# A change to a kernel

A Trainium2 kernel in raw Bass. Each change is traced through the code before it is run; then its result is given, and at the end why.

## The inputs

The reference program's inputs, by name, type and shape:

~~~text
L0_attn_inputs: float32 [8, 512, 256]
L0_attn_W_qkv: float32 [256, 4096]
L0_attn_W_out: float32 [2048, 256]
L0_ffn_alpha: float32 []
L0_ffn_w_gate: float32 [256, 8]
L0_ffn_b_gate: float32 [8]
L0_ffn_W1m: float32 [256, 1024]
L0_ffn_b1m: float32 [1024]
L0_ffn_W2m: float32 [1024, 256]
L0_ffn_b2m: float32 [256]
L0_ffn_W1e: float32 [8, 256, 1024]
L0_ffn_b1e: float32 [8, 1024]
L0_ffn_W2e: float32 [8, 1024, 256]
L0_ffn_b2e: float32 [8, 256]
L1_attn_W_write: float32 [256, 256]
L1_attn_W_read: float32 [256, 256]
L1_attn_decay: float32 [4]
L1_attn_log_alpha: float32 [4]
L1_ffn_g1: float32 [256]
L1_ffn_g2: float32 [256]
L1_ffn_wq: float32 [256, 256]
L1_ffn_wk: float32 [256, 64]
L1_ffn_wv: float32 [256, 64]
L1_ffn_wo: float32 [256, 256]
L1_ffn_gate: float32 [256, 4]
L1_ffn_w1: float32 [4, 256, 768]
L1_ffn_w2: float32 [4, 768, 256]
L1_ffn_w3: float32 [4, 256, 768]
~~~

## The kernel

This version passes the check below. Parts that the changes do not touch are left out, as marked.

~~~python
from contextlib import ExitStack
import concourse.bass as bass
import numpy as np
from concourse import mybir
F32 = mybir.dt.float32
F32R = mybir.dt.float32r
U32 = mybir.dt.uint32
ALU = mybir.AluOpType
ACT = mybir.ActivationFunctionType
AX = mybir.AxisListType
ds = bass.ds
P = 128
B, S, D = 8, 512, 256
KT = D // P
TT = S // P
# ... lines 16 to 18 left out
KVH = 16
HD = 64
def hold(ctx, nc, spent=None):
# ... lines 22 to 25 left out
    def sem(name):
        held = ctx.enter_context(nc.semaphore(name))
        if spent is not None:
            spent.append(held)
        return held
    return sb, ps, sem
def wait_alone(engine, semaphore, value, ticks):
    engine.wait_ge(semaphore, value)
    engine.sem_inc(ticks, 1)
# ... lines 35 to 41 left out
def layernorm_phase(nc, x_dram, ident, xh, xl, xsum, acc, w_gate, b_gate, alpha, row_sb, coef_sb, spent):
    XR = 3
    with ExitStack() as ctx:
        sb, ps, sem = hold(ctx, nc, spent)
# ... lines 46 to 57 left out
        at = sb("gt_at", [B, 8], U32)
# ... lines 59 to 95 left out
        def _(pool):
            pool.memset(ident[:], 0.0).then_inc(id_done, 1)
            pool.wait_ge(id_done, 1)
            pool.affine_select(out=ident[:], in_=ident[:], compare_op=ALU.not_equal, fill=1.0, base=0,
# ... lines 100 to 108 left out
        def _(dve):
# ... lines 110 to 132 left out
            count = [0]
            def link(ins):
                count[0] += 1
                ins.then_inc(chain, 1)
                dve.wait_ge(chain, count[0])
# ... lines 138 to 194 left out
        def _(pe):
            pe.wait_ge(id_done, 2)
            for n in range(B):
# ... lines 198 to 201 left out
                for k in range(KT):
                    for i in range(TT):
                        ins = pe.transpose(xT_ps[n % 3][k][:, P * i:P * i + P], x_in[n % XR][:, i, P * k:P * k + P], ident[:])
# ... lines 205 to 210 left out
def network_phase(nc, x_dram, w1_all, w2_all, b1_all, b2_all, ident, rows, coef, w1_early, w2_early, early_loaded,
                  xh_dram, xl_dram, acc, x1_dram, spent):
    R = B * NF
    with ExitStack() as ctx:
        sb, ps, sem = hold(ctx, nc)
# ... lines 216 to 253 left out
        pool_ticks, sp_ticks = sem("nw_pool_ticks"), sem("nw_sp_ticks")
# ... lines 255 to 258 left out
        def _(sp):
# ... lines 260 to 288 left out
            with sp.Fori(0, B // 2) as pair:
                for bp in range(2):
                    b = pair * 2 + bp
                    for f in range(NF):
                        r = pair * (2 * NF) + (bp * NF + f)
                        par = (NF * bp + f) % 2
                        wait_alone(sp, w_low, r * MT + MT, sp_ticks)
                        load_weights((r + 2) % R, par)
                        wait_alone(sp, gelued, r * MT + 1, sp_ticks)
                        wait_alone(sp, b_sum, r + 1, sp_ticks)
                        load_biases((r + 1) % R, 1 - par)
                        if f == 0:
                            wait_alone(sp, added, b * 2 + 2, sp_ticks)
                            sp.dma_start(x1_view[ds((b + (B - 1)) % B, 1)].rearrange("b p i d -> p (b i) d"), x_nat[:])\
                                .then_inc(stored, 16)
                        if f == 1:
                            wait_alone(sp, stored, b * 16 + 16, sp_ticks)
                            load_nat(b)
                    wait_alone(sp, hid_ready, b * (NF * MT) + NF * MT, sp_ticks)
# ... lines 308 to 316 left out
        def pieces(par, m):
            c = slice(m * P, m * P + P)
# ... lines 319 to 321 left out
        def _(pool):
            def split_high(count, par, m):
                for raw, high, _ in pieces(par, m):
                    ins = pool.tensor_scalar(high, raw, 1.0, 1.0, ALU.mult, ALU.mult)
                ins.then_inc(w_high, 1)
            pool.wait_ge(early_loaded, 32)
            for m in range(LEAD):
                if m == MT // 2:
                    pool.wait_ge(raw_loaded[0], 48)
                raw, high, low = pieces(0, m)[1]
                pool.tensor_scalar(high, raw, 1.0, 1.0, ALU.mult, ALU.mult).then_inc(w2_first, 1)
                if m < LEAD // 2:
                    pool.wait_ge(w2_first, m + 1)
                    pool.tensor_tensor(low, raw, high.bitcast(F32), ALU.subtract).then_inc(w2_rest, 1)
# ... lines 336 to 338 left out
            with pool.Fori(0, B // 2) as pair:
                for bp in range(2):
                    for f in range(NF):
                        r = pair * (2 * NF) + (bp * NF + f)
                        par = (bp * NF + f) % 2
                        for m in range(MT):
                            U = r * MT + m
                            if m == MT - LEAD:
                                wait_alone(pool, raw_loaded[1 - par],
                                           (pair * NF + (bp * NF + f + 1) // 2) * 48 + 48, pool_ticks)
                                wait_alone(pool, unit_done, r * MT + SLOTS, pool_ticks)
                            split_high(U + (LEAD + 1), par if m < MT - LEAD else 1 - par, (m + LEAD) % MT)
        @block.scalar
        def _(act):
# ... lines 353 to 358 left out
            for m in range(LEAD):
                raw, high, _ = pieces(0, m)[0]
                act.activation(high, raw, ACT.Copy).then_inc(w1_first, 1)
            with act.Fori(0, B // 2) as pair:
# ... lines 363 to 384 left out
        def _(dve):
            def first_low(m, which, count):
                dve.wait_ge(count, m + 1)
                raw, high, low = pieces(0, m)[which]
                return dve.tensor_tensor(low, raw, high.bitcast(F32), ALU.subtract)
# ... lines 390 to 394 left out
            def split_low(count, par, m):
                dve.wait_ge(w_high, count)
                for raw, high, low in pieces(par, m):
                    ins = dve.tensor_tensor(low, raw, high.bitcast(F32), ALU.subtract)
                ins.then_inc(w_low, 1)
            def mix(b, b_before):
                dve.wait_ge(gated, b + 1)
                for k in range(KT):
                    ins = dve.tensor_tensor(zT[:, k, :], zT[:, k, :], acc[:, k, ds(b_before * S, S)], ALU.mult)
# ... lines 404 to 415 left out
            with dve.Fori(0, B // 2) as pair:
# ... lines 417 to 451 left out
        def _(pe):
            pe.sem_inc(unit_done, SLOTS)
            def hidden_sums(U, pair, c):
# ... lines 455 to 459 left out
                w = slice(m * P, m * P + P)
# ... lines 461 to 465 left out
            def output_sums(U, c):
# ... lines 467 to 473 left out
                for k in range(KT):
                    w = slice(k * P, k * P + P)
# ... lines 476 to 480 left out
            def turn(b, half):
# ... lines 482 to 485 left out
                for i in range(2):
                    for k in range(KT):
                        at = (2 * half + i) * P
                        ins = pe.transpose(z_ps[:, i * D + k * P:i * D + k * P + P], zT[:, k, at:at + P], ident[:])
# ... lines 490 to 492 left out
            with pe.Fori(0, B // 2) as pair:
# ... lines 494 to 501 left out
def head_attention_phase(nc, w_heads, wo_heads, slopes, ident, xh, xl, acc, xh_dram, xl_dram, row_sb, coef_sb,
                         rows_dram, coef_dram, rows, coef, w1_all, w2_all, w1_early, w2_early, early_loaded, spent):
    with ExitStack() as ctx:
        sb, ps, sem = hold(ctx, nc, spent)
        rel = sb("at_rel", [P, S])
        slope_sb = sb("at_slope", [P, 2 * KVH])
        bias = sb("at_bias", [P, 2, S])
        w_raw = [sb(f"at_w_raw{i}", [P, KT, 256]) for i in range(2)]
        wo_raw = [sb(f"at_wo_raw{i}", [P, D]) for i in range(2)]
        wh, wl = (sb(f"at_w{x}", [P, KT, 256], F32R) for x in "hl")
        woh, wol = (sb(f"at_wo{x}", [P, D], F32R) for x in "hl")
        qst = [sb(f"at_q{i}", [P, 2, S], F32R) for i in range(2)]
        k_twice = [sb(f"at_k_twice{i}", [P, 2, S], F32R) for i in range(2)]
        vT = sb("at_vT", [P, S])
        v = [sb(f"at_v{i}", [P, TT, HD]) for i in range(2)]
# ... lines 517 to 526 left out
        m_ps = [ps(f"at_m_ps{i}") for i in range(3)]
# ... lines 528 to 534 left out
        w_split = sem("at_w_split")
        wo_split = sem("at_wo_split")
        w_chain = sem("at_w_chain")
        scaled = sem("at_scaled")
        proj = sem("at_proj")
        scored = sem("at_scored")
        turned = sem("at_turned")
        summed = sem("at_summed")
        q_high = sem("at_q_high")
        k_high = sem("at_k_high")
        vT_out = sem("at_vT_out")
        exped = sem("at_exped")
        o_high = sem("at_o_high")
        odd_out = sem("at_odd_out")
        even_out = sem("at_even_out")
        biased = sem("at_biased")
        masked = sem("at_masked")
        recips = sem("at_recips")
# ... lines 553 to 558 stand in the diff
            return (j + TT - 1) % TT
        def turned_half(half):
            return t_ps[half][:].rearrange("p (h k q) -> p h k q", h=2, q=HD)
        def turned_at(j):
            qt = block_of(j)
            return slice(qt % 2 if qt < 2 else 0, (qt % 2 if qt < 2 else 0) + qt + 1)
        def score_at(j):
# ... lines 566 to 576 stand in the diff
        @block.sync
        def _(sp):
            sp.dma_start(slope_sb[:], slopes).then_inc(slope_loaded, 16)
            for i in range(2):
                sp.dma_start(w_raw[i][:], w_heads[i]).then_inc(w_loaded[i], 16)
                sp.dma_start(wo_raw[i][:], wo_heads[i]).then_inc(w_loaded[i], 16)
            def copy_k(count, par):
                sp.wait_ge(proj_out, count)
                sp.dma_start(k_twice[par][HD:P, :, :].bitcast(F32), k_twice[par][0:HD, :, :].bitcast(F32))\
                    .then_inc(k_copied[par], 16)
            sp.dma_start(rows_dram, row_sb[:]).then_inc(gate_out, 16)
            sp.dma_start(coef_dram, coef_sb[:]).then_inc(gate_out, 16)
# ... lines 589 to 592 left out
            sp.dma_start(coef[:], coef_dram.rearrange("(a b) f -> a (b f)", a=1).broadcast_to([P, B * NF]))\
                .then_inc(gate_back, 16)
            sp.wait_ge(gate_back, 32)
            row = sp.value_load(rows[0:1, 0:1], min_val=0, max_val=E0)
            sp.dma_start(w1_early[:], w1_all[ds(row, 1)].rearrange("e (k p) h -> p (e k) h", p=P)).then_inc(early_loaded, 16)
            sp.dma_start(w2_early[:], w2_all[ds(row, 1), 0:HID // 2].rearrange("e (m p) d -> p (e m) d", p=P))\
                .then_inc(early_loaded, 16)
            with sp.Fori(0, KVH // 2) as jj:
                for jp in range(2):
                    j = jj * 2 + jp
                    with sp.Fori(0, PAIRS) as pair:
                        for par in range(2):
# ... lines 605 to 611 stand in the diff
                    sp.dma_start(wo_raw[jp][:], wo_heads[ds((j + 2) % KVH, 1)].rearrange("a p n -> p (a n)"))\
                        .then_inc(w_loaded[jp], 16)
            sp.wait_ge(early_loaded, 32)
            sp.wait_ge(spilled, 32 * B)
            for i in range(2):
                sp.wait_ge(w_loaded[i], 32 * (KVH // 2 + 1))
                sp.wait_ge(k_copied[i], 16 * (KVH * B // 2 + 1))
        @block.gpsimd
        def _(pool):
            pool.iota(rel[:], [[-1, S]], base=S - P, channel_multiplier=1,
                      allow_small_or_imprecise_dtypes=True).then_inc(consts, 1)
            pool.wait_ge(consts, 1)
            pool.affine_select(out=rel[:], in_=rel[:], compare_op=ALU.is_ge, fill=BIG, base=S - P,
                               pattern=[[-1, S]], channel_multiplier=1).then_inc(consts, 1)
            def split(hi, lo, raw, n):
                pool.tensor_scalar(hi, raw, 1.0, 1.0, ALU.mult, ALU.mult).then_inc(w_chain, 1)
                pool.wait_ge(w_chain, n + 1)
                return pool.tensor_tensor(lo, raw, hi.bitcast(F32), ALU.subtract)
            def scale(t, j):
                wait_alone(pool, recips, t * TT + (j + 1), pool_ticks)
                for u in (2 * j, 2 * j + 1):
                    p = p_sb[:, u, 0:(block_of(j) + 1) * P]
                    pool.tensor_scalar(p, p, recip[:, u:u + 1], 1.0, ALU.mult, ALU.mult).then_inc(scaled, 1)
            def body(t):
# ... lines 636 to 643 stand in the diff
                for jp in range(2):
                    j = jj * 2 + jp
# ... lines 646 to 659 stand in the diff
        def _(act):
            def take_q(count, par):
                act.wait_ge(proj, count)
                act.activation(qst[par][:, 0, :], m_ps[1 - par][:], ACT.Copy, scale=-HD ** -0.5).then_inc(q_high, 1)
# ... lines 664 to 670 stand in the diff
                act.wait_ge(masked, n * 8 + (u + 3))
                act.activation(p_sb[:, u, 0:N], p_sb[:, u, 0:N], ACT.Exp, bias=nmax[:, u:u + 1],
                               scale=-1.0, accum_out=total[:, u:u + 1]).then_inc(exped, 1)
            def turn_out(n, j, par):
                qt = block_of(j)
                act.wait_ge(turned, n * TT + (3 if j == 1 else j + 1))
                act.activation(pT[par][:, :, 0:qt + 1, qt * P + HD:qt * P + P], turned_half(1)[:, :, turned_at(j), :],
                               ACT.Copy).then_inc(odd_out, 1)
            def take_o(n, par):
                act.wait_ge(summed, n + 1)
# ... lines 681 to 704 stand in the diff
                    turn_out(t, 3, par)
                    for u in range(4, 8):
                        exps(t + 1, u)
            take_o(KVH * B, 1)
        @block.vector
        def _(dve):
            dve.sem_inc(even_out, 1)
            dve.sem_inc(masked, 2)
            for tile in (woh, wol):
                dve.tensor_copy(tile[:], acc[:, 0, 0:D])
            dve.memset(v[1][:], 0.0)
            dve.memset(pT[1][:], 0.0).then_inc(zeroed, 1)
            dve.wait_ge(slope_loaded, 16)
            dve.wait_ge(consts, 2)
            def set_bias(j, first, count):
                for h in range(2):
                    at = h if first else ds((j * 2 + h) % (2 * KVH), 1)
                    slope = slope_sb[:, h:h + 1] if first else slope_sb[:, at]
                    dve.tensor_scalar(bias[:, h, :], rel[:], slope, None, ALU.mult).then_inc(biased, 1)
                dve.wait_ge(biased, count)
            def q_rest(n, par):
                dve.wait_ge(q_high, n + 1)
                dve.scalar_tensor_tensor(out=qst[par][:, 1, :], in0=m_ps[1 - par][:], scalar=-HD ** -0.5,
                                         in1=qst[par][:, 0, :].bitcast(F32), op0=ALU.mult, op1=ALU.subtract)\
                    .then_inc(proj_out, 1)
            def k_rest(n, par):
                dve.wait_ge(k_high, n + 1)
                dve.tensor_tensor(k_twice[par][0:HD, 1, :], m_ps[par][0:HD, :], k_twice[par][0:HD, 0, :].bitcast(F32),
# ... lines 733 to 739 stand in the diff
                wait_alone(dve, scored, n * 8 + (6 if 2 <= u < 6 else u + 1), dve_ticks)
                dve.tensor_tensor_reduce(out=p_sb[:, u, 0:N], in0=s_ps[u % 2][:, score_at(u // 2)],
                                         in1=bias[:, u % 2, S - N:S], scale=1.0, scalar=BIG, op0=ALU.add,
                                         op1=ALU.min, accum_out=nmax[:, u:u + 1]).then_inc(masked, 1)
            def invert(n, j):
                dve.wait_ge(exped, n * 8 + (2 * j + 2))
                dve.reciprocal(recip[:, 2 * j:2 * j + 2], total[:, 2 * j:2 * j + 2]).then_inc(recips, 1)
            def turn_out(n, j, par):
                qt = block_of(j)
                dve.wait_ge(turned, n * TT + (3 if j == 1 else j + 1))
                dve.tensor_copy(pT[par][:, :, 0:qt + 1, qt * P:qt * P + HD], turned_half(0)[:, :, turned_at(j), :])\
                    .then_inc(even_out, 1)
            def add_out(n, par, b, m, skipped=0):
                dve.wait_ge(proj, out_count(n, m) + (-skipped))
                at = acc[:, m, ds(b * S, S)]
                dve.tensor_tensor(at, m_ps[2 if m else par][:], at, ALU.add).then_inc(proj_out, 1)
            def rest_o(n, par):
                dve.wait_ge(o_high, n + 1)
                dve.tensor_tensor(ol[par][:], o_ps[:], oh[par][:].bitcast(F32), ALU.subtract).then_inc(o_low, 1)
            def body(t, par, b_before, new_head=None):
                if new_head is not None:
                    dve.wait_ge(masked, t * 8 + 10)
                    set_bias(new_head, False, new_head * 2 + 2)
                turn_out(t, 0, par)
# ... lines 764 to 786 stand in the diff
            values(3, 0)
            k_rest(1, 1)
            q_rest(1, 1)
            for u in range(2 * TT):
                mask(0, u)
            for j in range(3):
                invert(0, j)
            with dve.Fori(0, KVH) as j:
                with dve.Fori(0, PAIRS - 1) as pair:
                    for par in range(2):
                        body(j * B + pair * 2 + par, par, (pair * 2 + (par + B - 1)) % B)
                body(j * B + (B - 2), 0, B - 3)
# ... lines 799 to 805 stand in the diff
                terms = [(wh, xh), (wl, xh), (wh, xl)]
                for i, (weight, x) in enumerate(terms):
                    for k in range(KT):
                        if i == 2 and k == 0 and last is not None:
                            last()
                        ins = pe.matmul(bank[:], weight[:, k, w:w + P], x[:, k, ds(b * S, S)],
                                        start=(i == 0 and k == 0), stop=(i == 2 and k == KT - 1))
                ins.then_inc(proj, 1)
# ... lines 814 to 833 stand in the diff
            def turnable(n, before, upto):
                pe.wait_ge(even_out, n * TT + (before + 1))
                pe.wait_ge(odd_out, n * TT + (before + 1))
                pe.wait_ge(scaled, n * 8 + 2 * upto)
            def score(n, par, j, late=None):
                u, qt = 2 * j, block_of(j)
                at = slice(qt * P, qt * P + P)
                N = (qt + 1) * P
                if j != 2:
                    pe.wait_ge(masked, n * 8 + (u + 2))
                for i, (q, k) in enumerate([(0, 0), (1, 0), (0, 1)]):
                    if i == 2 and late is not None:
                        late()
                    for h in range(2):
                        rows = slice(HD * h, HD * h + HD)
                        ins = pe.matmul(s_ps[h][:, score_at(j)], qst[par][rows, q, at], k_twice[par][rows, k, 0:N],
                                        start=(i == 0), stop=(i == 2))
                        if i == 2:
                            ins.then_inc(scored, 1)
            def turn(j):
                qt = block_of(j)
                for h in range(2):
                    for k in range(qt + 1):
                        for half in range(2):
                            rows = slice(HD * half, HD * half + HD)
                            ins = pe.transpose(turned_half(half)[:, h, turned_at(j).start + k, :],
                                               p_sb[rows, 2 * j + h, k * P:k * P + P], ident[rows, rows])
                ins.then_inc(turned, 1)
            def weigh(n, par, last=None):
                for k in range(TT):
                    if k == TT - 1 and last is not None:
                        last()
                    for h in range(2):
# ... lines 867 to 910 stand in the diff
            pe.wait_ge(proj_out, 5)
            pe.wait_ge(k_copied[1], 16)
            pe.wait_ge(even_out, 1)
# ... lines 914 to 929 stand in the diff
EPS_RMS = 1.1920928955078125e-07
def recurrence_phase(nc, x1_dram, w_write, w_read, decay, log_alpha, ident, y, r1, s_dram):
    with ExitStack() as ctx:
        sb, ps, sem = hold(ctx, nc)
        x_in = [sb(f"rc_x{i}", [P, TT, D]) for i in range(2)]
        stats = sb("rc_stats", [P, TT, 6])
        mv = sb("rc_mv", [P, TT, 2])
        std = sb("rc_std", [P, 2, TT])
        rstd = sb("rc_rstd", [P, TT])
        squares = sb("rc_squares", [P, TT, D])
        sq_sum = sb("rc_sq_sum", [P, TT])
        eps = sb("rc_eps", [P, 2])
# ... lines 942 to 1143 left out
        def _(pe):
            def turn(n, k):
# ... lines 1146 to 1150 left out
                for i in range(TT):
                    ins = pe.transpose(n_ps[k][:, P * i:P * i + P], y[:, n * TT + i, P * k:P * k + P], ident[:])
# ... lines 1153 to 1161 left out
            def dots(n, g, t):
# ... lines 1163 to 1165 left out
                for h in range(2):
                    rows = slice(HD * h, HD * h + HD)
                    pe.matmul(d_ps[t % 2][h][:, 0:WIDTHS[t]], yT[n % 2][rows, g, P * t:P * t + P],
                              yT[n % 2][rows, g, 1 + P * t:1 + S], start=True, stop=True).then_inc(dotted, 1)
            def reads(n, g, i):
# ... lines 1171 to 1175 left out
                for h in range(2):
                    head = 2 * g + h
                    ins = pe.matmul(r_ps[g][HD * h:HD * h + HD, P * i:S], v[n % 2][:, i, HD * head:HD * head + HD],
# ... lines 1179 to 1243 left out
    m, block, half, h, r = np.ix_(range(2), range(2), range(2), range(4), range(QD // 2))
# ... lines 1245 to 1266 left out
def attention_phase(nc, w_proj, w_out, g1, ropes, spreads, ident, y, r1, recip_dram):
    with ExitStack() as ctx:
        sb, ps, sem = hold(ctx, nc)
# ... lines 1270 to 1300 left out
        m_ps = [ps(f"aa_m_ps{i}") for i in range(2)]
# ... lines 1302 to 1353 left out
        def bank_of(n, name):
            return m_ps[PLACE[n, name] % 2]
        def made_by(n, name):
            return PLACE[n, name] + 1
        def out_by(i):
            return BY_ACT[0:i + 1].count(BY_ACT[i])
# ... lines 1360 to 1428 left out
        def _(pool):
# ... lines 1430 to 1439 left out
            for i in range(2):
                for e in range(2):
                    pool.wait_ge(cleared, 2 * i + e + 1)
                    other = slice(64 - 64 * e, P - 64 * e)
                    pool.tensor_copy(k_all[i][other, e, :, :], pT[0][other, :, 0:S]).then_inc(cleared, 1)
            pool.wait_ge(cleared, 5)
            def turn_k(n):
                pool.wait_ge(dve_out, out_by(PLACE[n, "kk"]))
                low = slice(0, P // 2)
# ... lines 1449 to 1452 left out
            def turn_q(n, m):
                count = 14 * n + 7 * m
                low, high = slice(0, P // 2), slice(P // 2, P)
# ... lines 1456 to 1458 left out
                pool.wait_ge(q_turned, count + 2)
                pool.tensor_tensor(turn1[:, m, :], turn1[:, m, :], turn2[:, m, :], ALU.add).then_inc(q_turned, 1)
                pool.wait_ge(q_turned, count + 3)
                pool.tensor_scalar(q_parts[low, m, 0, :], turn1[low, m, :], 1.0, 1.0, ALU.mult, ALU.mult).then_inc(q_turned, 1)
                pool.tensor_scalar(q_parts[high, m, 1, :], turn1[high, m, :], 1.0, 1.0, ALU.mult, ALU.mult).then_inc(q_turned, 1)
                pool.wait_ge(q_turned, count + 5)
                pool.tensor_tensor(q_parts[high, m, 0, :], turn1[low, m, :], q_parts[low, m, 0, :].bitcast(F32), ALU.subtract)\
                    .then_inc(q_turned, 1)
                pool.wait_ge(q_turned, count + 6)
                pool.tensor_tensor(q_parts[low, m, 1, :], turn1[high, m, :], q_parts[high, m, 1, :].bitcast(F32), ALU.subtract)\
                    .then_inc(q_turned, 1)
                pool.wait_ge(q_turned, count + 7)
# ... lines 1471 to 1478 left out
        def _(act):
# ... lines 1480 to 1487 left out
            def take_k(n, g):
                act.wait_ge(made, made_by(n, f"k{g}"))
                for e in range(2):
                    row = slice(64 * e, 64 * e + M_ROW)
                    ins = act.activation(k_all[n % 2][row, e, g, :], bank_of(n, f"k{g}")[row, :], ACT.Copy)
                ins.then_inc(act_out, 1)
# ... lines 1494 to 1513 left out
            def take(job):
# ... lines 1515 to 1520 left out
                if job and job[1][0] == "k" and job[1] != "kk":
                    take_k(job[0], int(job[1][1]))
# ... lines 1523 to 1541 left out
        def _(dve):
            low, high = slice(0, P // 2), slice(P // 2, P)
# ... lines 1544 to 1548 left out
            def take_k(n):
                dve.wait_ge(made, made_by(n, "kk"))
                bank = bank_of(n, "kk")
                dve.tensor_tensor(turn1[low, 2, :], bank[low, :], rope[low, 2, :], ALU.mult)
                dve.tensor_tensor(turn2[low, 2, :], bank[high, :], rope[high, 2, :], ALU.mult).then_inc(dve_out, 1)
            def take_v(n):
                dve.wait_ge(made, made_by(n, "v"))
                dve.tensor_copy(v[n % 2][:, :, :, 0:QD], bank_of(n, "v")[:, 0:TT * KV1 * QD]
                                .rearrange("p (i g d) -> p i g d", g=KV1, d=QD)).then_inc(dve_out, 1)
# ... lines 1558 to 1571 left out
            def part(G):
# ... lines 1573 to 1591 left out
            def take(job):
# ... lines 1593 to 1595 left out
                if name == "kk":
                    take_k(n)
                if name == "v":
                    take_v(n)
# ... lines 1600 to 1607 left out
            for i in range(2):
                dve.tensor_copy(twice[:, i, :], ident[:]).then_inc(set_up, 1)
            take_k(0)
# ... lines 1611 to 1618 left out
            part(0)
# ... lines 1620 to 1624 left out
            for n in range(B):
                for s in range(STEPS1):
                    G, h = group_of(n, s), s % REP
                    if h == 0 and G + 1 < GROUPS:
                        part(G + 1)
# ... lines 1630 to 1651 left out
        def _(pe):
            def bank_free(n, name):
# ... lines 1654 to 1656 left out
            def turn_x(n, k):
                pe.wait_ge(xr_made, n * TT + TT)
                bank_free(n, f"x{k}")
                for i in range(TT):
                    ins = pe.transpose(bank_of(n, f"x{k}")[:, P * i:P * i + P], xr[:, i, P * k:P * k + P], ident[:])
                ins.then_inc(made, 1)
            def project(n, name):
                if name == "kk":
                    pe.wait_ge(act_out, out_by(PLACE[n, "x1"]))
                bank_free(n, name)
                for k in range(KT):
                    ins = pe.matmul(bank_of(n, name)[:], wp[:, k, PROJ[name]:PROJ[name] + P], xrT[:, k, :],
                                    start=(k == 0), stop=(k == KT - 1))
                ins.then_inc(made, 1)
            def project_v(n):
                bank_free(n, "v")
# ... lines 1673 to 1678 left out
            def spread_k(n, g):
                bank_free(n, f"k{g}")
                pe.wait_ge(k_low, n + 1)
                pe.matmul(bank_of(n, f"k{g}")[:], spread[:, 1, g, :], kk[:], start=True, stop=True).then_inc(made, 1)
            def spread_q(n, i):
                bank_free(n, f"p{i}")
# ... lines 1685 to 1688 left out
            def turn_minus(n, g):
                bank_free(n, f"M{g}")
                pe.wait_ge(parted, 2 * (n * KV1 + g) + 2)
                for i in range(TT):
                    ins = pe.transpose(bank_of(n, f"M{g}")[0:2 * REP, i * P:i * P + P],
                                       minus[:, i].rearrange("p h c -> p (h c)").bitcast(F32), ident[:])
                ins.then_inc(made, 1)
            def project_out(n, half):
                pe.wait_ge(normed, 2 * n + 2)
                bank_free(n, f"out{half}")
                for i in range(2):
                    at = (2 * half + i) * P
                    for pair in range(2):
                        ins = pe.matmul(bank_of(n, f"out{half}")[:, i * D:i * D + D], oT[:, pair, at:at + P], wo[:, pair, :],
                                        start=(pair == 0), stop=(pair == 1))
                ins.then_inc(made, 1)
            def score(G, h, i):
                n, g = divmod(G, KV1)
                head = g * REP + h
                N = (i + 1) * P
                done = (G * REP + h) * TT + i
                if h == 0 and i == 0:
                    pe.wait_ge(act_out, out_by(max(PLACE[n, f"k{g}"], PLACE[n, f"p{2 * g}"])))
                if h == 2 and i == 0:
                    pe.wait_ge(act_out, out_by(PLACE[n, f"p{2 * g + 1}"]))
                if done >= 2:
                    pe.wait_ge(masked, done - 1)
                pe.matmul(a_ps[i % 2][:, 0:N], q_all[n % 2][:, head // 2, N - P:N], k_all[n % 2][:, head % 2, g, 0:N],
                          start=True, stop=True).then_inc(scored, 1)
            def piece(n, s, part):
# ... lines 1719 to 1721 left out
                done = (n * STEPS1 + s) * PIECES + part
                if h == 0 and part == 0:
# ... lines 1724 to 1726 left out
                blocks = (((0, 0),), ((1, P), (3, 0)), ((2, 0),))[part]
# ... lines 1728 to 1733 left out
            def weigh(G, k):
                n, g = divmod(G, KV1)
                if k == 0:
                    pe.wait_ge(exped, REP * PIECES * (G + 1))
                    if G > 0:
                        pe.wait_ge(o_out, G)
                for h in range(REP):
                    ins = pe.matmul(o_ps[VP * h:VP * h + VP, k * P:S], v[n % 2][:, k, g, :],
                                    pT[G % 2][:, h, BLOCK_AT[k]:BLOCK_AT[k] + S - k * P], start=(k == 0), stop=(k == TT - 1))
                if k == TT - 1:
                    ins.then_inc(weighed, 1)
            def side(job):
# ... lines 1746 to 1750 left out
                if name == "kk" or name[0] == "q":
                    project(n, name)
# ... lines 1753 to 1760 left out
                if name[0:3] == "out":
                    project_out(n, int(name[3]))
# ... lines 1763 to 1772 left out
            for h in range(REP):
                for i in range(TT):
                    score(0, h, i)
                for name in (("v",), ("q1",), ("k1",), ("p2", "p3", "M0"))[h]:
                    side((0, name))
            for h in range(REP):
                for i in range(TT):
                    score(1, h, i)
# ... lines 1781 to 1783 left out
            for n in range(B):
                for s in range(STEPS1):
# ... lines 1786 to 1788 left out
                    if ahead:
                        score(G + 2, h, 0)
                    side(side_job(n, s, 0))
                    piece(n, s, 1)
                    if ahead:
                        score(G + 2, h, 1)
                    if h == 1 and G > 0:
                        weigh(G - 1, 1)
                    if h == 2 and G > 0:
                        weigh(G - 1, 2)
                        weigh(G - 1, 3)
                    piece(n, s, 2)
                    if ahead:
                        score(G + 2, h, 2)
                    side(side_job(n, s, 1))
                    if h == 0 and G > 0:
                        weigh(G - 1, 0)
                    if ahead:
                        score(G + 2, h, 3)
            for k in range(TT):
                weigh(GROUPS - 1, k)
            for half in range(2):
                project_out(B - 1, half)
# ... lines 1812 to 1815 left out
CH = 2
NT = B * TT
# ... lines 1818 to 1841 left out
        at = t * TT + i
        pool.indirect_dma_start(xg[:, i, :], None, rows_dram, bass.IndirectOffsetOnAxis(places[:, at:at + 1], 0))\
            .then_inc(got, 16)
def routing_phase(nc, g2, gate, tables, ident, y, w1, w3, w2, w13_raw, w2_raw, w_loaded, owner, places, shares, xg, got,
# ... lines 1846 to 1848 left out
    with ExitStack() as ctx:
        sb, ps, sem = hold(ctx, nc)
# ... lines 1851 to 1874 left out
        part = sb("rt_part", [P, 2, CH, NT])
# ... lines 1876 to 1910 left out
        def _(sp):
# ... lines 1912 to 1917 left out
            for b in range(B):
                at = slice(b * TT, b * TT + TT)
# ... lines 1920 to 1957 left out
        def _(dve):
# ... lines 1959 to 1980 left out
            count = [1]
            def link(ins):
                count[0] += 1
                ins.then_inc(chain, 1)
                dve.wait_ge(chain, count[0])
# ... lines 1986 to 2048 left out
            link(dve.tensor_copy(part[:], part_u[:]))
            def each(column, n):
                return column.rearrange("p (n a) -> p n a", a=1).broadcast_to([P, PER, n])
            tile_of, lane_of = (part[:, i].rearrange("p c t -> p (c t)") for i in range(2))
            share_of = weight[:].rearrange("p c t -> p (c t)")
            for j in range(PARTS):
                at = slice(j * PER, j * PER + PER)
# ... lines 2056 to 2073 left out
        def _(pe):
            def turn(b, par):
                pe.wait_ge(normed, b * TT + TT)
                for k in range(KT):
                    for i in range(TT):
                        ins = pe.transpose(y_ps[par][k][:, P * i:P * i + P], yr[:, b * TT + i, P * k:P * k + P], ident[:])
# ... lines 2080 to 2109 left out
def expert_phase(nc, w1, w3, w2, g2, w13_raw, w2_raw, w_loaded, ident, y, owner, places, shares, xg, got, rows_dram,
                 acc_dram, x1_dram, s_dram, out_dram):
    with ExitStack() as ctx:
        sb, ps, sem = hold(ctx, nc)
# ... lines 2114 to 2152 left out
        def pieces(t, m):
            p, c = t % 2, slice(m * P, m * P + P)
# ... lines 2155 to 2157 left out
        def sides(b):
# ... lines 2159 to 2162 left out
            spare = [raw[:].rearrange("p c k (i d) -> p (c k i) d", d=D)[:, n * TT:n * TT + TT, :]
                     for raw in w13_raw for n in range(3)]
# ... lines 2165 to 2204 left out
        def _(act):
            def split_high(t, m):
# ... lines 2207 to 2210 left out
                for raw, high, _ in pieces(t, m):
                    ins = act.activation(high, raw, ACT.Copy)
# ... lines 2213 to 2251 left out
        def _(dve):
            dve.sem_inc(gated, 2)
            dve.wait_ge(g2_loaded, 16)
            def split_low(t, m):
                dve.wait_ge(w_high, t * M1 + m + 1)
                for raw, high, low in pieces(t, m):
                    ins = dve.tensor_tensor(low, raw, high.bitcast(F32), ALU.subtract)
# ... lines 2259 to 2301 left out
        def _(pe):
            def turn_x(t):
# ... lines 2304 to 2306 left out
                for k in range(KT):
                    for i in range(TT):
                        ins = pe.transpose(x_ps[k][:, P * i:P * i + P], xg[t % XRING][:, i, P * k:P * k + P], ident[:])
                ins.then_inc(turned, 1)
            def hidden_sums(t, m):
# ... lines 2312 to 2316 left out
                for c, bank in ((0, a_ps[m % 2]), (1, b_ps[m % 2])):
                    for i, (w, x) in enumerate([(w13h[p], xh[p]), (w13l[p], xh[p]), (w13h[p], xl[p])]):
                        for k in range(KT):
                            ins = pe.matmul(bank[:], w[:, c, k, m * P:m * P + P], x[:, k, :],
                                            start=(i == 0 and k == 0), stop=(i == 2 and k == KT - 1))
                ins.then_inc(ready, 1)
            def output_sums(t, m):
# ... lines 2324 to 2328 left out
                for i in range(TT):
                    bank = o_ps[i // 2][:, i % 2 * D:i % 2 * D + D]
                    for j, (h, w) in enumerate([(hh, w2h[p]), (hl, w2h[p]), (hh, w2l[p])]):
                        ins = pe.matmul(bank, h[:, m % RING1, i * P:i * P + P], w[:, m, :],
# ... lines 2333 to 2345 left out
def recurrent_kernel(nc, x, w_heads, wo_heads, slopes, w_gate, b_gate, alpha, w1_all, w2_all, b1_all, b2_all, w_write,
# ... lines 2347 to 2356 left out
    with ExitStack() as whole:
        sb, _, _ = hold(whole, nc)
        ident = sb("ident", [P, P])
        spent = []
        with ExitStack() as layer0:
# ... lines 2362 to 2371 left out
            with ExitStack() as mixer:
# ... lines 2373 to 2375 left out
                layernorm_phase(nc, x, ident, xh, xl, xsum, acc, w_gate, b_gate, alpha, row_sb, coef_sb, spent)
                head_attention_phase(nc, w_heads, wo_heads, slopes, ident, xh, xl, acc, xh_dram, xl_dram, row_sb, coef_sb,
                                     rows_dram, coef_dram, rows, coef, w1_all, w2_all, w1_early, w2_early, early_loaded, spent)
            network_phase(nc, x, w1_all, w2_all, b1_all, b2_all, ident, rows, coef, w1_early, w2_early, early_loaded,
                          xh_dram, xl_dram, acc, x1_dram, spent)
        with ExitStack() as layer1:
# ... lines 2382 to 2384 left out
            recurrence_phase(nc, x1_dram, w_write, w_read, decay, log_alpha, ident, y, r1, s_dram)
            attention_phase(nc, w_proj, w_out, g1, ropes, spreads, ident, y, r1, recip_dram)
            with ExitStack() as experts:
# ... lines 2388 to 2396 left out
                routing_phase(nc, g2, gate1, routes, ident, y, w1, w3, w2, w13_raw, w2_raw, w_loaded, owner, places, shares,
                              xg, got, yr_dram, moe_dram)
                expert_phase(nc, w1, w3, w2, g2, w13_raw, w2_raw, w_loaded, ident, y, owner, places, shares, xg, got, yr_dram,
                             moe_dram, x1_dram, s_dram, out)
def lay_out(inputs):
# ... lines 2402 to 2408 left out
    w_qkv, n_q, n_kv = a["L0_attn_W_qkv"], 2 * KVH * HD, KVH * HD
    heads = [w_qkv[:, lo:hi].reshape(KT, P, KVH, -1) for lo, hi in
             ((0, n_q), (n_q, n_q + n_kv), (n_q + n_kv, n_q + 2 * n_kv))]
    slopes = (2.0 ** (-2.0 ** (-(np.log2(2 * KVH) - 3)))) ** np.arange(1, 2 * KVH + 1, dtype=np.float32)
    wq, wk, wv = a["L1_ffn_wq"], a["L1_ffn_wk"], a["L1_ffn_wv"]
    return {
        "x": a["L0_attn_inputs"],
        "w_heads": np.ascontiguousarray(join(heads, 3).transpose(2, 1, 0, 3)),
        "wo_heads": a["L0_attn_W_out"].reshape(KVH, P, D),
# ... lines 2418 to 2453 left out
~~~

## The check

Each version is built for the chip and then run in the instruction-level simulator with its race detector on. The run must end, and the outputs must be finite and agree with the reference within bounds. A version can fail by a data race, a semaphore race, a deadlock, NaN or inf, wrong values, a read of memory that it has not written, or a refusal by the build. The simulator fills memory that was never written with NaN and refuses most reads of bytes that still belong to an earlier tile. The race detector takes semaphore waits and drains, with what follows from them, as order. Queue order serves between TensorE's matmuls and transposes, except in the row-tile case below; on another engine it does not order a compute instruction's write after an earlier compute instruction's read, whatever the distance. It also counts as data races, when nothing orders them, two engines on one PSUM bank and 32-partition quadrant, reads included; two matmuls from different row tiles of one tiling mode into one bank and quadrant; and two Pool instructions in which different Q7 cores both read or both write the same 16 partitions, the cores being counted from each operand's start partition. A wait on an engine's compute instruction covers its earlier compute instructions. Most reads of SBUF or PSUM bytes last written under another tensor's name are refused, padding included.

## Change 1, to the kernel above

~~~diff
--- before.py
+++ after.py
@@ -553,6 +553,7 @@
         proj_out = sem("at_proj_out")
         o_low = sem("at_o_low")
         zeroed = sem("at_zeroed")
+        sp_ticks = sem("at_sp_ticks")
         pool_ticks, dve_ticks, pe_ticks = sem("at_pool_ticks"), sem("at_dve_ticks"), sem("at_pe_ticks")
         block = ctx.enter_context(nc.Block())
         def block_of(j):
@@ -566,11 +567,11 @@
             first = P if block_of(j) == 1 else 0
             return slice(first, first + (block_of(j) + 1) * P)
         def kv_count(n):
-            return n * 5 + (-3)
+            return n * 5 + (-4)
         def q_count(n):
             return n * 5 + (-2)
         def v_count(n):
-            return n * 5 + 1
+            return n * 5 + 2
         def out_count(n, m):
             return n * 5 + (15 - m)
         PAIRS = B // 2
@@ -605,7 +606,7 @@
                             copy_k(kv_count(j * B + pair * 2 + (par + 2)), par)
                     to, half = ((xh_dram, xh), (xl_dram, xl))[jp]
                     sp.dma_start(to[:, :, ds(jj * S, S)], half[:, :, ds(jj * S, S)].bitcast(F32)).then_inc(spilled, 16)
-                    sp.wait_ge(w_split, j + 1)
+                    wait_alone(sp, w_split, 2 * j + 2, sp_ticks)
                     sp.wait_ge(wo_split, j + 1)
                     sp.dma_start(w_raw[jp][:], w_heads[ds((j + 2) % KVH, 1)].rearrange("a p k n -> p (a k) n"))\
                         .then_inc(w_loaded[jp], 16)
@@ -636,8 +637,12 @@
                 scale(t, 3)
                 for j in range(3):
                     scale(t + 1, j)
+            def split_heads(raw, part, n):
+                at = slice(part * P, part * P + P)
+                split(wh[:, :, at], wl[:, :, at], raw[:, :, at], n).then_inc(w_split, 1)
             pool.wait_ge(w_loaded[0], 32)
-            split(wh[:], wl[:], w_raw[0][:], 0).then_inc(w_split, 1)
+            for part in range(2):
+                split_heads(w_raw[0], part, part)
             for j in range(3):
                 scale(0, j)
             with pool.Fori(0, KVH // 2) as jj:
@@ -646,14 +651,15 @@
                     body(j * B)
                     pool.wait_ge(proj, j * (5 * B) + out_count(-1, 0))
                     wait_alone(pool, w_loaded[jp], jj * 32 + 32, pool_ticks)
-                    split(woh[:], wol[:], wo_raw[jp][:], j * 2 + 1).then_inc(wo_split, 1)
-                    body(j * B + 1)
-                    with pool.Fori(1, PAIRS - 1) as pair:
-                        for par in range(2):
-                            body(j * B + pair * 2 + par)
-                    pool.wait_ge(proj, j * (5 * B) + q_count(B - 1))
+                    split(woh[:], wol[:], wo_raw[jp][:], j * 3 + 2).then_inc(wo_split, 1)
+                    with pool.Fori(1, B - 3) as b:
+                        body(j * B + b)
+                    pool.wait_ge(proj, j * (5 * B) + kv_count(B - 1))
                     wait_alone(pool, w_loaded[1 - jp], (jj + jp) * 32 + 32, pool_ticks)
-                    split(wh[:], wl[:], w_raw[1 - jp][:], j * 2 + 2).then_inc(w_split, 1)
+                    split_heads(w_raw[1 - jp], 1, j * 3 + 3)
+                    body(j * B + (B - 3))
+                    wait_alone(pool, proj, j * (5 * B) + q_count(B - 1), pool_ticks)
+                    split_heads(w_raw[1 - jp], 0, j * 3 + 4)
                     body(j * B + (B - 2))
                     body(j * B + (B - 1))
         @block.scalar
@@ -664,7 +670,8 @@
             def take_k(count, par):
                 act.wait_ge(proj, count)
                 act.activation(k_twice[par][0:HD, 0, :], m_ps[par][0:HD, :], ACT.Copy).then_inc(k_high, 1)
-            def take_v(par):
+            def take_v(count, par):
+                act.wait_ge(proj, count)
                 act.activation(vT[HD:P, :], m_ps[par][HD:P, :], ACT.Copy).then_inc(vT_out, 1)
             def exps(n, u):
                 N = (block_of(u // 2) + 1) * P
@@ -681,24 +688,24 @@
                 act.activation(oh[par][:], o_ps[:], ACT.Copy).then_inc(o_high, 1)
             act.sem_inc(odd_out, 1)
             take_k(1, 0)
-            take_v(0)
+            take_v(1, 0)
             take_q(2, 0)
             take_k(4, 1)
-            take_v(1)
+            take_v(4, 1)
             take_q(5, 1)
             for u in range(2 * TT):
                 exps(0, u)
             with act.Fori(0, KVH * B // 2) as pair:
                 for par in range(2):
                     t = pair * 2 + par
+                    take_k(kv_count(t + 2), par)
                     turn_out(t, 0, par)
+                    take_v(v_count(t + 1), par)
                     exps(t + 1, 0)
                     exps(t + 1, 1)
                     take_o(t, 1 - par)
-                    take_k(kv_count(t + 2), par)
                     turn_out(t, 1, par)
                     turn_out(t, 2, par)
-                    take_v(par)
                     exps(t + 1, 2)
                     exps(t + 1, 3)
                     take_q(q_count(t + 2), par)
@@ -733,7 +740,7 @@
                                   ALU.subtract).then_inc(proj_out, 1)
             def values(count, par):
                 dve.wait_ge(proj, count)
-                dve.tensor_copy(v[par][:].rearrange("p i d -> p (i d)"), m_ps[par][:, 0:TT * HD])\
+                dve.tensor_copy(v[par][:].rearrange("p i d -> p (i d)"), m_ps[2][:, 0:TT * HD])\
                     .then_inc(proj_out, 1)
             def mask(n, u):
                 N = (block_of(u // 2) + 1) * P
@@ -764,23 +771,23 @@
                 invert(t, 3)
                 mask(t + 1, 0)
                 mask(t + 1, 1)
+                k_rest(t + 2, par)
                 dve.wait_ge(summed, t + 1)
                 values(v_count(t + 1), 1 - par)
-                rest_o(t, 1 - par)
-                k_rest(t + 2, par)
                 turn_out(t, 1, par)
                 turn_out(t, 2, par)
                 for u in range(2, 6):
                     mask(t + 1, u)
                 invert(t + 1, 0)
+                rest_o(t, 1 - par)
                 turn_out(t, 3, par)
                 q_rest(t + 2, par)
                 mask(t + 1, 6)
                 mask(t + 1, 7)
                 invert(t + 1, 1)
                 invert(t + 1, 2)
-                add_out(t + (-1), 1 - par, b_before, 1)
-                add_out(t + (-1), 1 - par, b_before, 0)
+                add_out(t + (-1), par, b_before, 1)
+                add_out(t + (-1), par, b_before, 0)
             set_bias(0, True, 2)
             k_rest(0, 0)
             q_rest(0, 0)
@@ -799,7 +806,7 @@
                 body(j * B + (B - 1), 1, B - 2, new_head=j + 1)
             rest_o(KVH * B, 1)
             for m in (1, 0):
-                add_out(KVH * B - 1, 1, B - 1, m, skipped=3)
+                add_out(KVH * B - 1, 0, B - 1, m, skipped=2)
         @block.tensor
         def _(pe):
             def project(bank, w, b, last=None):
@@ -814,20 +821,20 @@
             def project_q(n, par, b, last):
                 project(m_ps[1 - par], 0, b, last)
             def project_kv(n, par, b, last):
-                project(m_ps[par], P, b, last)
+                project(m_ps[1 - par], P, b, last)
             def turn_v(n, par):
                 for i in range(TT):
-                    ins = pe.transpose(m_ps[par][:, HD * i:HD * i + HD], vT[HD:P, P * i:P * i + P], ident[HD:P, HD:P])
+                    ins = pe.transpose(m_ps[2][:, HD * i:HD * i + HD], vT[HD:P, P * i:P * i + P], ident[HD:P, HD:P])
                 ins.then_inc(proj, 1)
-            def project_out(n, par, bank_free, last):
+            def project_out(par, o_ready, bank_free, last):
                 for m in (1, 0):
                     bank = m_ps[2 if m else par]
                     if m == 0:
                         bank_free()
                     for i, (w, o) in enumerate([(woh, oh), (wol, oh), (woh, ol)]):
-                        if m == 0 and i == 2:
-                            last()
-                        ins = pe.matmul(bank[:], w[:, m * P:m * P + P], o[par][:], start=(i == 0), stop=(i == 2))
+                        if i == 2:
+                            (o_ready if m else last)()
+                        ins = pe.matmul(bank[:], w[:, m * P:m * P + P], o[1 - par][:], start=(i == 0), stop=(i == 2))
                     ins.then_inc(proj, 1)
             def values_free(n):
                 pe.wait_ge(vT_out, n + 1)
@@ -867,44 +874,44 @@
                         ins = pe.matmul(o_ps[HD * h:HD * h + HD, k * P:S], v[par][:, k, :],
                                         pT[par][:, h, k, k * P:S], start=(k == 0), stop=(k == TT - 1))
                 ins.then_inc(summed, 1)
-            def body(t, half, par, b_next, new_head=None, new_out=None):
-                def pair_turnable():
-                    turnable(t, 1, 3)
-                    pe.wait_ge(proj_out, v_count(t + 1))
-                def next_turnable():
-                    turnable(t, 3, 4)
-                    pe.wait_ge(o_low, t + 1)
+            def body(t, half, par, b, new_keys=None, new_queries=None, new_out=None):
+                def values_turnable():
+                    values_free(t + 1)
+                    pe.wait_ge(proj_out, out_count(t + (-2), 1))
                 def next_unit():
                     turnable(t + 1, 0, 1)
                     pe.wait_ge(k_copied[par], half * 16 + 32)
                 turn(0)
-                score(t + 1, 1 - par, 0, lambda: values_free(t + 1))
+                score(t + 1, 1 - par, 0, values_turnable)
                 turn_v(t + 1, 1 - par)
-                weigh(t + (-1), 1 - par, lambda: pe.wait_ge(proj_out, out_count(t + (-2), 0)))
-                if new_head is not None:
-                    pe.wait_ge(w_split, new_head + 1)
-                project_kv(t + 2, par, b_next, pair_turnable)
+                weigh(t + (-1), 1 - par, lambda: turnable(t, 1, 3))
                 turn(1)
                 turn(2)
                 score(t + 1, 1 - par, 1)
                 score(t + 1, 1 - par, 2)
-                project_q(t + 2, par, b_next, next_turnable)
+                if new_queries is not None:
+                    pe.wait_ge(w_split, new_queries * 2 + 2)
+                project_q(t + 2, par, (b + 2) % B, lambda: turnable(t, 3, 4))
                 turn(3)
                 score(t + 1, 1 - par, 3)
                 if new_out is not None:
                     pe.wait_ge(wo_split, new_out + 1)
-                project_out(t + (-1), 1 - par, lambda: pe.wait_ge(proj_out, q_count(t + 2)), next_unit)
+                project_out(par, lambda: pe.wait_ge(o_low, t + 1), lambda: pe.wait_ge(vT_out, t + 3),
+                            lambda: pe.wait_ge(proj_out, q_count(t + 2)))
+                if new_keys is not None:
+                    pe.wait_ge(w_split, new_keys * 2 + 1)
+                project_kv(t + 3, par, (b + 3) % B, next_unit)
             pe.wait_ge(zeroed, 1)
-            pe.wait_ge(w_split, 1)
+            pe.wait_ge(w_split, 2)
             project(m_ps[0], P, 0)
             project(m_ps[1], 0, 0)
             values_free(0)
-            pe.wait_ge(proj_out, 1)
             turn_v(0, 0)
             pe.wait_ge(proj_out, 2)
             project(m_ps[1], P, 1)
-            pe.wait_ge(proj_out, 3)
             project(m_ps[0], 0, 1)
+            pe.wait_ge(proj_out, 5)
+            project(m_ps[0], P, 2)
             pe.wait_ge(k_copied[0], 16)
             for j in range(TT):
                 score(0, 0, j)
@@ -914,16 +921,13 @@
             pe.wait_ge(odd_out, 1)
             pe.wait_ge(scaled, 2)
             with pe.Fori(0, KVH) as j:
-                body(j * B, j * PAIRS, 0, 2)
-                body(j * B + 1, j * PAIRS, 1, 3, new_out=j)
-                with pe.Fori(1, PAIRS - 1) as pair:
-                    for par in range(2):
-                        body(j * B + pair * 2 + par, j * PAIRS + pair, par, pair * 2 + (par + 2))
-                body(j * B + (B - 2), j * PAIRS + (PAIRS - 1), 0, 0, new_head=j + 1)
-                body(j * B + (B - 1), j * PAIRS + (PAIRS - 1), 1, 1)
+                for b in range(B):
+                    body(j * B + b, j * PAIRS + b // 2, b % 2, b, j + 1 if b == B - 3 else None,
+                         j + 1 if b == B - 2 else None, j if b == 1 else None)
             weigh(KVH * B - 1, 1)
-            pe.wait_ge(o_low, KVH * B + 1)
-            project_out(KVH * B - 1, 1, lambda: (pe.wait_ge(proj_out, 5 * KVH * B + 5), pe.wait_ge(vT_out, KVH * B + 2)), lambda: None)
+            pe.wait_ge(proj_out, 5 * KVH * B + 5)
+            pe.wait_ge(o_high, KVH * B + 1)
+            project_out(0, lambda: pe.wait_ge(o_low, KVH * B + 1), lambda: None, lambda: None)
 RH = D // HD
 WIDTHS = [S - P * i for i in range(TT)]
 STARTS = [sum(WIDTHS[:i]) for i in range(TT)]
~~~

### Trace

1. Hunks in order.
 - New semaphore `sp_ticks`.
 - `kv_count` becomes 5n-4 and `v_count` 5n+2.
 - SP waits `w_split` at `2 * j + 2` through `wait_alone`.
 - Pool splits `wh`/`wl` in two column halves, with new `w_chain` indices, loops and `proj` waits.
 - ACT: `take_v` gets a wait; `take_k` and `take_v` move earlier.
 - DVE: `values` reads `m_ps[2]`; `k_rest` moves earlier, `rest_o` later; `add_out` uses `par`, with `skipped=2`.
 - PE: KV projection runs three units ahead into `m_ps[1 - par]`, `turn_v` goes to `m_ps[2]`, `project_out` gets new callbacks; prologue, loop and tail are rewritten.

2. `proj` counts. Prologue: KV0 1, Q0 2, turn_v(0) 3, KV1 4, Q1 5, KV2 6. Body t: turn_v(t+1) 5t+7, Q(t+2) 5t+8, out m=1 5t+9, m=0 5t+10, KV(t+3) 5t+11. The functions give `v_count(t+1)` = 5t+7, `q_count(t+2)` = 5t+8, `out_count(t-1, m)` = 5t+10-m, `kv_count(t+3)` = 5t+11. All agree.

3. `proj_out` counts. Prologue: k_rest(0) 1, q_rest(0) 2, values 3, k_rest(1) 4, q_rest(1) 5. Body t: k_rest(t+2) 5t+6, values(t+1) 5t+7, q_rest(t+2) 5t+8, add_out 5t+9 and 5t+10. SP's `copy_k(kv_count(t+2))` waits 5t+6, which is right.

4. Bank `m_ps[2]`. Can `turn_v(t+1)` overwrite the m=1 output of body t-1? `values_turnable` waits `out_count(t-2, 1)` = 5t+4, exactly that `add_out`. Can out m=1 overwrite V before `values(t+1)` reads it? `score(t+1, .., 3)` waits `masked` at 8(t+1)+8, which is `mask(t+1, 5)` (masks reach 8n+u+3), and DVE issues that after `values`. Closed. All of columns 0:256 are written by four 64-column transposes before `values` reads them.

5. Bank `m_ps[par]` in body t holds KV(t+2). Readers are take_k, take_v (partitions 64-127, ACT) and k_rest (partitions 0-63, DVE). ACT and DVE may overlap here, but in different quadrants; the Trainium skill's PSUM page says that different quadrants of one bank do not collide. Take_k and k_rest share quadrants but are ordered by `k_high`. The m=0 output follows `vT_out >= t+3`, and k_rest lies before `mask(t+1, 5)`. Closed.

6. Bank `m_ps[1 - par]`: Q(t+2) is written over the m=0 output of body t-1. `score(t+1, .., 1)` waits `mask(t+1, 1)`, which DVE issues after that `add_out`. KV(t+3) then follows `proj_out >= q_count(t+2)`, which covers q_rest and, through `q_high`, take_q. Parity: (t+3)%2 = 1-par, the bank `take_k(.., par)` reads in body t+1. Closed.

7. Does out m=1 read `oh` before it is written? `o_ready` comes only at i == 2, while i == 0 and 1 already read `oh[1 - par]`. The wait before it is `turnable(t, 3, 4)` in project_q: `odd_out >= 4t+4`, ACT's `turn_out(t, 2)`. ACT issues `take_o(t)` before `turn_out(t, 1)` and `turn_out(t, 2)`, so that wait covers it. `ol` is read only at i == 2, after `o_low >= t+1`. In the tail, `o_high >= 129` stands explicitly. Closed.

8. `o_ps`: `weigh(t-1)` in body t overwrites what `take_o(t-1)` and `rest_o(t-1)` read. `o_low >= t` was waited in body t-1's project_out. `oh`/`ol` of body t are written after `summed >= t+1`, later than the PE reads two bodies back.

9. `vT`: `take_v(t+2)` waits 5t+7, so turn_v(t+1) has read the buffer; `values_free(t+1)` waits `vT_out` t+2. Prologue: take_v(1) waits 4, beyond turn_v(0) at 3.

10. `k_twice[par]`: `take_k(t+2)` waits 5t+6, KV(t+2) at the end of body t-1, after all score(t). At t=0 KV2 (count 6) stands before `score(0, 0, j)`: could take_k(2) overwrite K0 while scores read it? ACT first runs `exps(0, 0..7)`; the last needs mask(0,7), which needs `scored` 8. That orders all the scores, and they waited `k_copied[0] >= 16`. The copy for t+2 has its count half*16+32 waited in `next_unit` before 5t+11, so copy t+4, which needs k_rest(t+4), cannot share an open count. Closed.

11. Prologue banks. KV1 into `m_ps[1]` follows `proj_out` 2 (Q0 read). Q1 into `m_ps[0]` follows `vT_out` 1 and k_rest(0) under the same 2. KV2 into `m_ps[0]` follows 5, so take_q(1) and q_rest(1) are done. The removed wait at 3 protected V0 in a bank that now is `m_ps[2]`. Body 0's Q2 into `m_ps[1]` has `vT_out` 2 and `proj_out` 5 before it.

12. Pool halves. `w_chain`: initial n=0,1; per head 3j+2, 3j+3, 3j+4, each waiting n+1, next head 3j+5: consistent. Bodies 0, then 1..4 (`Fori(1, 5)`), 5, 6, 7. Keys (columns P:2P) wait 40j+31, KV(7) from body 4. Queries wait 40j+33, Q(7) from body 5. PE needs `w_split` 2j+3 before KV of the next head (body 5) and 2j+4 before its Q (body 6). For j=0: 3 and 4, after the initial 2. At j=15 the same sums hold. The `w_split` increment on `lo` follows the `w_chain` wait on `hi`. SP reloads `w_raw[jp]` after 2j+2, both halves of head j.

13. Deadlock. Before body 5, Pool waits 40j+31; PE's wait there, `turnable(5, 0, 1)`, needs scale(5,0), issued in Pool body 4. Before body 6, Pool waits 33; Q(7) needs scale(5,3), in Pool body 5, itself before the second split. Pool body 5 also needs recips of unit 6, of which DVE issues the last two (invert(6,1) and invert(6,2)) behind masks fed by score(6,3), after Q(7) and before the key wait at body 5's end; that wait was satisfied earlier. Output weights: Pool waits 40j+10 after body 0, and PE reaches it without later Pool work; PE's `wo_split` wait is in body 1. No cycle.

14. DVE and ACT order. DVE k_rest needs take_k, first in the ACT body. DVE values needs turn_v and weigh, whose `turnable(t, 1, 3)` needs turn_out(t,0) on both engines and scales of Pool body t-1. rest_o needs take_o, before ACT's turn_out(t,1). invert(t+1,0) needs exps(t+1,1), before take_o. PE's `o_low` wait needs DVE up to rest_o, which needs score(t+1, 2) only. q_rest feeds PE's `last`; the final wait `next_unit` needs turn_out(t,3) and invert(t+1,0), both satisfied. No cycle.

15. Tail. After t=127, `proj` is 646 and `proj_out` 645. PE waits 5*128+5 = 645. Outputs reach 647 and 648; DVE waits 649-2 and 650-2. Buffers: `o[1]`, `m_ps[2]`, `m_ps[0]`; `add_out(.., 0, ..)` reads the same two.

16. Space and form: one semaphore more, against the 256 on the core, of which some are reserved; the total cannot be formed from the printed lines. `2 * j` has the loop expression on the right; the printed lines do not settle its support. New slices are plain 3-D SBUF patterns from partition 0, so the Q7 cores' partitions match.

17. No fault found. The riskiest new access is the early read of `oh[1 - par]`, closed by the `odd_out` wait in `turnable(t, 3, 4)`; next is KV2 ahead of score(0), closed by the prologue `exps`. The forecast is a pass, with small doubt over builder forms.

Verdict before the run: it passes the check (chance of passing: 88 in 100).

### Result

The version passed the check. It also gave the right result on a Trainium2 chip.

## Why change 1 passed

A near version failed with a data race:

~~~text
RaceCondition: Single-core race (core 0)
WRITE(at_oh1) without proper synchronization with prior op READ(at_oh1) which is PE instruction #12166, but this WRITE is only synchronized with PE instructions through #12164.
Prior Instruction I-3020 :  PE Matmult out=[dt.float32@at_m_ps2_set:[[512, 128], [1, 512]]] in=[dt.float32r@at_oh1_set:[[512, 128], [1, 512]], dt.float32r@at_wol_set+128:[[256, 128], [1, 128]]] start_tensor_calc=False stop_tensor_calc=False tile_size=(128, 128) tile_position=(0, 0) 
[cut]
~~~

From that version to this one:

~~~diff
--- before.py
+++ after.py
@@ -927,4 +927,5 @@
             weigh(KVH * B - 1, 1)
             pe.wait_ge(proj_out, 5 * KVH * B + 5)
+            pe.wait_ge(o_high, KVH * B + 1)
             project_out(0, lambda: pe.wait_ge(o_low, KVH * B + 1), lambda: None, lambda: None)
 RH = D // HD
~~~

The easiest place to break was the tail's early read of `oh[1]`. The old tail put `pe.wait_ge(o_low, KVH * B + 1)` before all of `project_out`. The new `project_out` calls `o_ready` only at `i == 2`, so the `i == 0` and `i == 1` matmuls already read `o[1 - par]`.

Inside the loop, `turnable(t, 3, 4)` waits `odd_out` at 4t+4, which is ACT's `turn_out(t, 2, par)`. ACT issues that after `take_o(t, 1 - par)`. After the last body no such wait follows `weigh(KVH * B - 1, 1)`. The final `take_o(KVH * B, 1)` is ordered after that weigh by `summed`, and only `pe.wait_ge(o_high, KVH * B + 1)`, value 129, makes PE wait for it before the `i == 0` and `i == 1` matmuls.

The near version lacks that line. Its message has ACT's write of `at_oh1` ordered with PE only through #12164, while PE #12166 reads `at_oh1` with `at_wol` into `at_m_ps2`. That is the `i == 1`, `m == 1` matmul. #12164 is likely the last matmul of the weigh, which the message does not name. PE had read the old contents.

The deciding rule is the check's: waits give the order between engines. The Trainium skill's overview likewise says engines synchronize only through semaphores. The near version on a chip: not run.

The trace in hindsight. The forecast was right. Step 7 decided it: it saw that `i == 0` and `i == 1` read `oh` ahead of `o_ready`, closed the loop with `odd_out` at 4t+4, and closed the tail with `o_high` at 129.

Recounted and holding: `proj` 646 and `proj_out` 645 after t=127, DVE waits of 647 and 648, Pool waits of 40j+31 and 40j+33, and `w_split` at 2j+3 and 2j+4. 

Step 16 left open whether `2 * j` is supported on a loop value; that was a doubt about the builder, and the build settles it. The simulator's pass supports the absence of a deadlock argued in steps 13 and 14, and the chip gave the right result.

To carry over. When a wait that stood before a whole matmul group moves to its last term, check each earlier term for what orders its operand. Check the loop and the peeled tail separately, because the wait that covers the loop may have no counterpart after the last trip.
